# A change to a kernel

A Trainium2 kernel in raw Bass. Each change is traced through the code before it is run; then its result is given, and at the end why.

## The inputs

From the reference program:

~~~python
kernel_name = 'mk_adj_resnorm_d2_adj_r2_be4c98'
~~~

The reference program's inputs, by name, type and shape:

~~~text
x: float32 [64, 128, 512]
adj: float32 [128, 128]
L0_gnn_bias: float32 [128]
L1_gnn_W_lang: float32 [512, 512]
L1_gnn_W_grav: float32 [512, 512]
L1_gnn_W_V: float32 [512, 512]
L1_gnn_W_O: float32 [512, 512]
L1_gnn_gate_logit: float32 []
L1_gnn_log_sigma: float32 []
~~~

## The kernel

This version passes the check below. Parts that the changes do not touch are left out, as marked.

~~~python
import math
from contextlib import ExitStack
import concourse.bass as bass
from concourse import mybir
F32 = mybir.dt.float32
F16 = mybir.dt.float16
BF16 = mybir.dt.bfloat16
I32 = mybir.dt.int32
ALU = mybir.AluOpType
ACT = mybir.ActivationFunctionType
AX = mybir.AxisListType
P = 128
EXPONENT = 0x7F800000
def wait(eng, sem, value):
    if not isinstance(value, int) or value > 0:
        eng.wait_ge(sem, value)
def build(nc, x, adj, bias, wlT, wgT, wv, woT, gate, log_sigma, out):
    B, L, NODES = x.shape
    assert L == P and NODES % P == 0
    KB = NODES // P
# ... lines 21 to 25 left out
    STEP = 1.0 / (0.3476 * (NODES - 1))
    CB = 4
    NC = B // CB
    LG = P // CB
    CL = L // LG
# ... lines 31 to 36 stand in the diff
    XW_DOWN, U_DOWN, VO_DOWN, V_DOWN = 2.0 ** -17, 2.0 ** -8, 2.0 ** -22, 2.0 ** -8
    M_DOWN, HALF_DOWN = 2.0 ** -16, 2.0 ** -6
    ALPHA = 1.0 / (X_UP * W_UP * XW_DOWN * A_UP)
    Z_UNIT = 1.0 / (H_UP * W_UP) / math.sqrt(M_DOWN * U_DOWN)
    BETA = 1.0 / (H_UP * W_UP * W_UP * VO_DOWN * W_UP * V_DOWN * K_UP)
    TAKEN, SELF, PAD, ABOVE = -1e30, -2e30, -3e30, 1e20
    NORM_EPS, LN_EPS, ROW_EPS = 1e-12, 1e-5, 1e-8
    x_chunk = x.rearrange("(c b) (g l) n -> c (b g) l n", b=CB, g=LG)
    x_group = x.rearrange("(g b) l n -> g l b n", b=GB)
    out_group = out.rearrange("(g b) l n -> g l b n", b=GB)
    with ExitStack() as ctx:
        def sb(name, shape, dt=F32):
            return ctx.enter_context(nc.sbuf_tensor(name, shape, dt))
        def sem(name):
            return ctx.enter_context(nc.semaphore(name))
        bank01 = [ctx.enter_context(nc.psum_tensor(f"bank{i}", [P, 512], F32)) for i in range(2)]
        pair23 = ctx.enter_context(nc.psum_tensor("pair23", [P, 2, 512], F32))
        bank = bank01 + [pair23[:, i, :] for i in range(2)]
        bank += [ctx.enter_context(nc.psum_tensor(f"bank{i}", [P, 512], F32)) for i in range(4, 8)]
        first_bank = bank[0:GB]
        cross_ps = [bank[4][:, 0:P], bank[1][:, 3 * P:4 * P], bank[2][:, 2 * P:3 * P], bank[3][:, P:2 * P]]
        ident = sb("ident", [P, P])
        ones = sb("ones", [P, P])
# ... lines 60 to 67 stand in the diff
        adj_sb = sb("adj_sb", [P, P])
        adj_h = sb("adj_h", [P, P], F16)
        adj_l = sb("adj_l", [P, P], F16)
        bias_c = sb("bias_c", [P, 1])
# ... lines 72 to 78 stand in the diff
        pw = sb("pw", [P, 8])
        ipw = sb("ipw", [P, 8])
        vo_scale = sb("vo_scale", [P, 4])
        vo_magn = sb("vo_magn", [P, KB + 1])
        vo_top = sb("vo_top", [KB, 1])
# ... lines 84 to 107 left out
        KIB = 1024
        arena = sb("arena", [P, 198 * KIB // 4])
# ... lines 110 to 122 left out
        TILES = B * L // P
        xn_h = at(0, [TILES, NODES], F16)
        xn_l = at(64 * KIB, [TILES, NODES], F16)
        xc = [at(k * KIB, [CL, NODES]) for k in (128, 136, 144, 152, 176, 184)]
        sq = [at(k * KIB, [CL // 2, NODES]) for k in (160, 164)]
        S = at(176 * KIB, [KB, NODES])
        work = at(184 * KIB, [KB, NODES + 8])
        ssum = [at((193 + 2 * i) * KIB - KIB // 2, [NODES]) for i in range(2)]
# ... lines 131 to 148 left out
        A = work[:, :, 0:NODES]
# ... lines 150 to 155 left out
        dinv_rep = rinv_rep[:]
        cross = rinv_rep
# ... lines 158 to 172 left out
        HALF = GB // 2
# ... lines 174 to 187 left out
        names = """consts_made picks_made const_steps small_in
            first_half sq_ready half_summed ssum_ready nrm_ps nrm_in nrm_ready rinv_made rinv_ready spread_ps xn_ready xn_h_ready xn_l_ready gram_ps cross_out gram_full
# ... lines 190 to 202 left out
        x_loaded = [sem(f"x_loaded{i}") for i in range(SLOTS)]
        def three(pe, dst, ah, al, bh, bl, start, stop):
            pe.matmul(dst, ah, bh, start=start, stop=False)
            pe.matmul(dst, ah, bl, start=False, stop=False)
            return pe.matmul(dst, al, bh, start=False, stop=stop)
        def per_item(c):
            return c.unsqueeze(2).broadcast_to([P, GB, P])
        def for_items(m):
            return m.unsqueeze(1).broadcast_to([P, GB, P])
        E_ORDER = list(reversed(range(KB)))
        block = ctx.enter_context(nc.Block())
        @block.sync
# ... lines 215 to 221 stand in the diff
            sp.dma_start(bias_c[:], bias).then_inc(s["small_in"], 16)
            sp.dma_start(gate_c[:], gate.broadcast_to([P, 1])).then_inc(s["small_in"], 16)
            sp.dma_start(ls_c[:], log_sigma.broadcast_to([P, 1])).then_inc(s["small_in"], 16)
            for c in range(SLOTS, NC):
# ... lines 226 to 232 stand in the diff
            sp.wait_ge(s["xn_l_ready"], (NC - 2) * CL)
            sp.dma_start(w_raw[3], woT.rearrange("(k p) e -> p k e", p=P)).then_inc(s["w_in3"], 16)
            sp.wait_ge(s["w_l_ready"], 1)
            sp.dma_start(first_x, x_group[0]).then_inc(s["w_in2"], 16)
            sp.wait_ge(s["gram_ps"], 4)
# ... lines 238 to 248 left out
            def turn_k(g):
                sp.wait_ge(s["kT_l_ready"], g + 1)
                wait(sp, s["out_ps"], g * GB)
                sp.dma_start_transpose(kT, k_parts.rearrange("p b n -> p (b n)")).then_inc(s["kT_in"], 16)
            def turn_h(g, slot):
                items = g * GB - GB
                wait(sp, s["v_ps"], items)
# ... lines 256 to 260 left out
            def inverses_along(g):
# ... lines 262 to 264 left out
                sp.dma_start(rn_row.rearrange("p b n -> p (b n)"),
                             rn_dram.rearrange("(o n) b -> o (n b)", o=1).broadcast_to([P, N4])).then_inc(s["rn_in"], 16)
# ... lines 267 to 285 left out
                sp.dma_start(out_group[NG - 1][:, b, :], y2[:, b, :]).then_inc(s["stored"], 16)
            sp.wait_ge(s["stored"], 16 * (NG - 1 + GB))
        @block.gpsimd
        def _(pool):
# ... lines 290 to 302 stand in the diff
                               pattern=[[-1, P]], channel_multiplier=1).then_inc(s["consts_made"], 1)
            pool.iota(rank_i[:], [[1, 8 * ROUNDS]], channel_multiplier=0).then_inc(s["rank_made"], 1)
            pool.wait_ge(s["rank_made"], 1)
# ... lines 306 to 312 stand in the diff
                               base=0, pattern=[[-1, P]], channel_multiplier=1).then_inc(s["picks_made"], 1)
            pool.affine_select(out=ident_neg, in_=ident_neg, compare_op=ALU.not_equal, fill=-1.0, base=0,
                               pattern=[[-1, P]], channel_multiplier=1).then_inc(s["picks_made"], 1)
            for c in range(NC):
                if c == 2:
                    pool.wait_ge(s["small_in"], 64)
                    pool.affine_select(out=mask[:], in_=adj_sb[:], compare_op=ALU.not_equal, fill=0.0, base=0,
                                       pattern=[[-1, P]], channel_multiplier=1).then_inc(s["consts_made"], 1)
                for t in range(CL):
                    pool.wait_ge(s["xn_h_ready"], c * CL + t + 1)
                    pool.tensor_tensor(xn_l[:, c * CL + t, :], xc[c % SLOTS][:, t, :], xn_h[:, c * CL + t, :],
                                       ALU.subtract).then_inc(s["xn_l_ready"], 1)
            def low(dst, raw, hi, pieces, done):
                n = dst.shape[1]
                for i in range(pieces):
                    mine = slice(i * n // pieces, (i + 1) * n // pieces)
                    last = pool.tensor_tensor(dst[:, mine, :], raw[:, mine, :], hi[:, mine, :], ALU.subtract)
# ... lines 330 to 332 left out
            for i in range(2):
                pool.wait_ge(s["w_h_ready"], i + 1)
                low(blocks(vo_l[i]), blocks(w_raw[2 + i]), blocks(vo_h[i]), 8, s["w_l_ready"])
# ... lines 336 to 338 left out
            low(blocks(first_x_l), blocks(first_x), blocks(first_x_h), 8, s["x_l_ready"])
            for b in range(GB):
                pool.wait_ge(s["xw_h_ready"], b + 1)
                low(xw_l[:, b, :, :], first_xw[:, b, :, :], xw_h[:, b, :, :], 2, s["xw_l_ready"])
            def upper_low(n, i):
                pool.wait_ge(s["w_h_ready"], 3 + n)
                pool.wait_ge(s["w_l_ready"], 2 + n)
                low(u_l[i], u_raw[i], u_h[i], BLOCKS // 2, s["w_l_ready"])
# ... lines 347 to 351 left out
            low(blocks(w3_l), blocks(vo_raw), blocks(w3_h), 8, s["w_l_ready"])
            def x_low(g, items):
                for b in items:
                    pool.wait_ge(s["x_up_ready"], g * GB - 2 * GB + (b + 1))
                    pool.wait_ge(s["x_h_ready"], g * GB + (b + 1))
                    low = pool.tensor_tensor(x_l[:, b, :], x_up[:, b, :], x_h[:, b, :], ALU.subtract)
                low.then_inc(s["x_l_ready"], 1)
# ... lines 359 to 370 left out
            body(NG - 2, (NG - 2) % 2, False, True)
        @block.tensor
        def _(pe):
            pe.wait_ge(s["consts_made"], 1)
# ... lines 375 to 397 stand in the diff
            def gram(c, rows, first=False, last=False, ts=range(CL)):
                for t in ts:
                    for r in rows:
                        o = bass.ds(c * CL + t, 1) if not isinstance(c, int) else slice(c * CL + t, c * CL + t + 1)
# ... lines 402 to 404 left out
                        end = last and t == CL - 1
                        mine, right = slice(r * P, (r + 1) * P), slice((r + 1) * P, NODES)
                        if not begin or r == 0:
                            cross_product(r, xh, xl, start=(begin and r == 0), stop=(end and r == 0))
                        mm = pe.matmul(bank[r][:, 0:NODES - r * P], xh[:, mine], xh[:, r * P:], start=begin,
# ... lines 410 to 412 left out
                        if r < KB - 1:
                            pe.matmul(bank[r][:, P:NODES - r * P], xh[:, mine], xl[:, right], start=False, stop=False)
                            mm = pe.matmul(bank[r][:, P:NODES - r * P], xl[:, mine], xh[:, right], start=False,
                                           stop=end)
                        if end:
                            mm.then_inc(s["gram_ps"], 1)
            def finish_diagonal(r):
                pe.wait_ge(s["cross_out"], r + 1)
                pe.matmul(bank[r][:, 0:P], ident[:], cross[:, r, :], start=False, stop=False, skip_group_check=True)
                pe.matmul(bank[r][:, 0:P], cross[:, r, :], ident[:], start=False, stop=True,
                          skip_group_check=True).then_inc(s["gram_full"], 1)
            def turn(dst, i, j):
                return pe.transpose(dst, S[:, i, j * P:(j + 1) * P], ident[:])
# ... lines 426 to 447 stand in the diff
                    c = j * 2 + u
                    spread(c + 1, (u + 1) % 2)
                    rows_01(c, u % 2, 0)
                    rows_01(c, u % 2, 1)
                    item_sums(c + 2, u % 2)
                    rows_01(c, u % 2, 2)
                    rows_01(c, u % 2, 3)
            for c in range(NC - 2, NC):
                if c + 1 < NC:
                    spread(c + 1, (c + 1) % 2)
                for t in range(CL):
                    rows_01(c, c % 2, t, last=(c == NC - 1))
# ... lines 460 to 462 left out
            gram(0, range(2, KB), ts=range(2, CL))
# ... lines 464 to 470 left out
            gram(1, range(2, KB), ts=range(1, CL))
            def needs_along(pair):
                pe.wait_ge(s["need_ready"], pair + 1)
                for t in range(2):
                    mm = pe.transpose(bank[6][0:1, t * P:(t + 1) * P], guess[:, 5, t:t + 1], ident[:])
                mm.then_inc(s["most_ready"], 1)
            for c in range(2, NC):
                if c < NC - 1:
# ... lines 479 to 482 left out
                if c == 3:
                    pe.wait_ge(s["magn_ready"], 4)
                    pe.wait_ge(s["magn_x"], 2)
                    pe.transpose(bank[4][0:8, 0:P], magn[:], ident[:]).then_inc(s["magn_all_ready"], 1)
# ... lines 487 to 493 left out
            def project_x(g, b, xh, xl, to=None):
                dst = bank[b] if to is None else to
                for k in range(KB):
                    mm = three(pe, dst[:, k * P:(k + 1) * P],
                               xh[:, b, k * P:(k + 1) * P], xl[:, b, k * P:(k + 1) * P],
                               adj_h[:], adj_l[:], start=True, stop=True)
                mm.then_inc(s["xw_ps"], 1)
            def turn_weight(i, j, ks=range(KB)):
# ... lines 502 to 504 left out
                wait(pe, s["wn_out"], n - 1)
                for k in ks:
                    mm = pe.matmul(bank[4 + j % 2][:, k * P:(k + 1) * P], w_raw[i][:, k, j * P:(j + 1) * P],
                                   ident_w[i], start=(k == 0), stop=(k == KB - 1), skip_group_check=True)
                if ks[-1] == KB - 1:
                    mm.then_inc(s["wn_ps"], 1)
# ... lines 511 to 523 left out
            def vo_product(d):
# ... lines 525 to 527 left out
                for f in range(KB):
                    mm = three(pe, bank[d][:], vo_h[0][:, f, d * P:(d + 1) * P], vo_l[0][:, f, d * P:(d + 1) * P],
                               vo_h[1][:, f, :], vo_l[1][:, f, :], start=(f == 0), stop=(f == KB - 1))
                mm.then_inc(s["vo_ps"], 1)
# ... lines 532 to 536 left out
            def upper_product(i, d):
# ... lines 538 to 542 left out
                for j in range(KB):
                    mm = three(pe, u_bank[i][d][:, 0:NODES - d * P],
                               wn_h[i][:, j, d * P:(d + 1) * P], wn_l[i][:, j, d * P:(d + 1) * P],
                               wn_h[i][:, j, d * P:], wn_l[i][:, j, d * P:], start=(j == 0), stop=(j == KB - 1))
                mm.then_inc(s["m_ps"], 1)
            def project_ahead(g):
                pe.wait_ge(s["x_l_ready"], g + 1)
                wait(pe, s["k_ready"], g - 1)
                if isinstance(g, int) and g == 1:
                    pe.wait_ge(s["u_out"], 2 * (2 * KB - 1))
                for b in range(GB):
                    if b == HALF and isinstance(g, int) and g == 2:
                        pe.wait_ge(s["kT_l_ready"], 1)
                    project_x(g, b, x_h, x_l, bank[4 + b])
            def mix_nodes(g, b, ks=range(KB)):
                if ks[0] == 0:
                    if isinstance(g, int) and g == 0:
                        pe.wait_ge(s["vo_out"], b + 1)
                    pe.wait_ge(s["xw_l_ready"], g * GB + (b + 1))
                    wait(pe, s["zl_l_ready"], g * GB - GB + (b + 1) if not isinstance(g, int) or g > 0 else 0)
                for k in ks:
                    if isinstance(g, int) and g == 0 and b == 0:
                        pe.wait_ge(s["an_l_ready"], k + 1)
                    mm = three(pe, bank[b][:], xw_h[:, b, k, :], xw_l[:, b, k, :],
                               an_h[:, k, :], an_l[:, k, :], start=(k == 0), stop=(k == KB - 1))
                if ks[-1] == KB - 1:
                    mm.then_inc(s["mix_ps"], 1)
            def first_turn(b):
                pe.wait_ge(s["h_ready"], b + 1)
                for k in range(KB):
                    mm = pe.transpose(bank[b][:, k * P:(k + 1) * P], h[0][:, b, k * P:(k + 1) * P], ident[:])
                mm.then_inc(s["hT_ps"], 1)
            def project_z(g, slot, i, freed, done):
                for n, e in enumerate(E_ORDER):
                    wait(pe, freed[0], freed[1] + (n + 1))
                    for k in range(e + 1):
                        block = UPPER[k] + e - k
                        mm = three(pe, bank[n][:], u_h[i][:, block, :], u_l[i][:, block, :],
                                   hT_h[slot][:, k, :, :], hT_l[slot][:, k, :, :], start=(k == 0), stop=(k == e))
                    mm.then_inc(done, 1)
            def half_products(i, slot, done):
                for b in range(GB):
                    for e in range(KB):
                        mm = three(pe, bank[4 + i][:, b * P:(b + 1) * P], z_h[i][:, e, b, :], z_l[i][:, e, b, :],
                                   hT_h[slot][:, e, b, :], hT_l[slot][:, e, b, :], start=(b == 0 and e == 0),
                                   stop=(b == GB - 1 and e == KB - 1))
                mm.then_inc(done, 1)
            def add_turned(i, done):
                for b in range(GB):
                    mine = bank[4 + i][:, b * P:(b + 1) * P]
                    pe.matmul(mine, half_h[i][:, b, :], ident_up[:], start=False, stop=False, skip_group_check=True)
                    mm = pe.matmul(mine, half_l[i][:, b, :], ident_up[:], start=False, stop=(b == GB - 1),
                                   skip_group_check=True)
                mm.then_inc(done, 1)
# ... lines 597 to 604 left out
            def value_products(slot, b, ks):
                for k in ks:
                    mm = three(pe, bank[b][:], hT_h[slot][:, k, b, :], hT_l[slot][:, k, b, :],
                               w3_h[:, k, :], w3_l[:, k, :], start=(k == 0), stop=(k == KB - 1))
                if ks[-1] == KB - 1:
                    mm.then_inc(s["v_ps"], 1)
            def turn_k(g):
                pe.wait_ge(s["k_ready"], g + 1)
                for b in range(GB):
                    mm = pe.transpose(bank[6][:, b * P:(b + 1) * P], k_mix[:, b, :], ident[:])
                mm.then_inc(s["kT_ps"], 1)
# ... lines 616 to 619 left out
            def body(g, slot, has_second):
                if isinstance(g, int) and g == 0:
# ... lines 622 to 624 left out
                if isinstance(g, int) and g == 0:
# ... lines 626 to 628 left out
                if isinstance(g, int) and g == 0:
# ... lines 630 to 649 left out
                if has_second and not (isinstance(g, int) and g == 0):
# ... lines 651 to 694 left out
            def degrees(rows):
                for i in rows:
                    pe.wait_ge(s["A_ready"], i + 1)
                    for k in range(KB):
                        mm = pe.matmul(bank[7][:, k:k + 1], A[:, i, k * P:(k + 1) * P], ones[:, 0:1],
                                       start=(i == 0 and k == 0), stop=(i == KB - 1 and k == KB - 1),
                                       skip_group_check=True)
                if rows[-1] == KB - 1:
                    mm.then_inc(s["deg_ps"], 1)
# ... lines 704 to 723 left out
            for k in range(KB):
                mm = pe.transpose(bank[6][:, k * P:(k + 1) * P], dinv_rep[:, k, :], ident[:])
            mm.then_inc(s["dinv_ps"], 1)
# ... lines 727 to 734 left out
            pe.transpose(bank[7][0:KB, 0:P], vo_magn[:, 0:KB], ident[:]).then_inc(s["vo_turned"], 1)
# ... lines 736 to 758 left out
        def _(act):
            act.preload_act_table_set("sqrt_and_others")
            def square(c, half):
                if c == 0 and half == 0:
# ... lines 763 to 785 stand in the diff
                for t in range(ts[0], ts[-1] + 1, n):
                    act.wait_ge(s["xn_ready"], c * CL + t + n)
                    act.activation(xn_h[:, c * CL + t:c * CL + t + n, :], xc[c % SLOTS][:, t:t + n, :],
# ... lines 789 to 817 stand in the diff
            for n, i in enumerate((1, 0)):
                act.wait_ge(s[f"w_in{i}"], 16)
                wait(act, s["magn_ready"], n)
                act.activation(squares, w_raw[i], ACT.Square, accum_out=magn[:, i:i + 1]).then_inc(s["magn_ready"], 1)
# ... lines 822 to 824 left out
            act.wait_ge(s["xn_l_ready"], NC * CL)
# ... lines 826 to 828 left out
            def deviation(pair):
                act.wait_ge(s["var_ready"], pair + 1)
                act.activation(guess[:, 3, :], guess[:, 3, :], ACT.Sqrt).then_inc(s["deviation_ready"], 1)
            def fill_out(dst, src, scale=1.0):
                act.activation(dst, src, ACT.Copy, scale=scale).then_inc(s["work_23_ready"], 1)
            act.wait_ge(s["S_turned"], 3)
            for dst, src in ((S[:, 1, 0:P], bank[7][:, 0:P]), (S[:, 2, 0:2 * P], bank[5][:, 0:2 * P]),
                             (S[:, 3, 0:2 * P], bank[6][:, 0:2 * P])):
                act.activation(dst, src, ACT.Copy).then_inc(s["S_ready"], 1)
# ... lines 838 to 841 left out
            act.activation(squares2, w_raw[2], ACT.Square, accum_out=magn[:, 2:3]).then_inc(s["magn_ready"], 1)
            deviation(0)
            act.wait_ge(s["magn_ready"], 3)
            act.activation(squares2[:, 0, 0:P], adj_sb[:], ACT.Square,
                           accum_out=magn[:, 4:5]).then_inc(s["magn_ready"], 1)
            act.wait_ge(s["scale_steps"], 2)
            act.activation(magn_top[:], magn_top[:], ACT.Sqrt).then_inc(s["roots_made"], 1)
            act.wait_ge(s["roots_made"], 1)
            act.activation(magn_diag[:], ident[0:8, 0:8], ACT.Copy, scale=magn_top[:]).then_inc(s["roots_made"], 1)
# ... lines 851 to 867 left out
            def x_high(g, slot, loads, items):
                act.wait_ge(s[f"x_in{slot}"], loads * 16)
                wait(act, s["xw_ps"], g * GB)
# ... lines 871 to 913 left out
            def vo_out(d):
# ... lines 915 to 917 left out
                act.activation(vo_squares[:, d, :], vo_raw[:, d, :], ACT.Square,
                               accum_out=vo_magn[:, d:d + 1]).then_inc(s["vo_magn_ready"], 1)
# ... lines 920 to 959 left out
            act.activation(deg_t[:], deg_m[:], ACT.Sqrt).then_inc(s["roots_made"], 1)
# ... lines 961 to 975 left out
            def first_roots(g, n):
                act.wait_ge(s["stats_ready"], g * 2 + (n + 1))
                mine = slice(n * HALF, (n + 1) * HALF)
                act.activation(ln1[:, 1, mine], mv[:, mine, 1], ACT.Ln, bias=eps_c[:]).then_inc(s["ln1_log"], 1)
                act.wait_ge(s["ln1_log"], g * 2 + (n + 1))
                act.activation(ln1[:, 2, mine], ln1[:, 1, mine], ACT.Exp, scale=-0.5).then_inc(s["ln1_exp"], 1)
            def first_norm(g, slot, b):
# ... lines 983 to 987 left out
                wait(act, s["hT_in"], g * TURNED - TURNED)
# ... lines 989 to 1000 left out
            def k_gravity(g, turned):
                act.wait_ge(s["cf_ready"], g + 1)
                wait(act, s["kT_in"], turned)
# ... lines 1004 to 1006 left out
            def body(g, slot, has_second, has_previous, loads=0):
# ... lines 1008 to 1018 left out
                if isinstance(g, int) and g == 0:
# ... lines 1020 to 1038 left out
                wait(act, s["graph_steps"], g * 4)
# ... lines 1040 to 1070 left out
            def last_body(g, slot):
# ... lines 1072 to 1092 left out
                for n in range(2):
                    mine = slice(n * HALF, (n + 1) * HALF)
                    act.wait_ge(s["ln2_var"], g + n + 1)
                    act.activation(ln2[:, 1, mine], ln2[:, 0, mine], ACT.Ln).then_inc(s["ln2_log"], 1)
                    act.wait_ge(s["ln2_log"], g + n + 1)
                    act.activation(ln2[:, 2, mine], ln2[:, 1, mine], ACT.Exp, scale=-0.5).then_inc(s["ln2_exp"], 1)
# ... lines 1099 to 1137 left out
            with act.Fori(0, NG // 2 - 2) as j:
                for t in (1, 2):
                    body(j * 2 + t, t % 2, True, True, j + (t // 2 + 2))
            body(NG - 3, (NG - 3) % 2, True, True, NG // 2)
            body(NG - 2, (NG - 2) % 2, False, True)
# ... lines 1143 to 1197 stand in the diff
            dve.wait_ge(s["consts_made"], 4)
            dve.wait_ge(s["w_in3"], 16)
            dve.scalar_tensor_tensor(squares2, w_raw[3], 1.0, w_raw[3], ALU.mult, ALU.mult,
                                     accum_out=magn[:, 3:4]).then_inc(s["magn_x"], 1)
            def fill_work(r, done):
# ... lines 1203 to 1207 left out
            def x_low(g, slot, items):
                for b in items:
                    dve.wait_ge(s["x_h_ready"], g * GB + (b + 1))
                    low = dve.scalar_tensor_tensor(x_l[:, b, :], xg[slot][:, b, :], up[:, 5:6], x_h[:, b, :], ALU.mult,
                                                   ALU.subtract)
                if items[-1] == GB - 1:
                    low.then_inc(s["x_l_ready"], 1)
# ... lines 1215 to 1220 left out
            MEAN, D, VAR, DEV, HIGH, NEED, LEFT, COUNT, PACE, T = range(10)
            C, U = T + COUNTS, T + 2 * COUNTS
            def pick(pair, n, between=lambda step: None):
# ... lines 1224 to 1261 left out
                for i in range(COUNTS):
                    dve.wait_ge(ps, n)
                    for t in range(2):
                        dve.tensor_scalar(tally[:, t, :], w[t][:, 0:NODES], g(T + i)[:, t:t + 1], 0.0, ALU.is_gt, ALU.add,
                                          accum_out=g(C + i)[:, t:t + 1]).then_inc(ps, 1)
# ... lines 1267 to 1286 left out
                for t in range(2):
                    dve.tensor_scalar(tally[:, t, :], w[t][:, 0:NODES], g(HIGH)[:, t:t + 1], 0.0, ALU.is_gt, ALU.add,
                                      accum_out=g(COUNT)[:, t:t + 1]).then_inc(ps, 1)
# ... lines 1290 to 1298 left out
                for t in range(2):
                    dve.tensor_scalar(cut[:, t, :], rank[:], g(NEED)[:, t:t + 1], PAD, ALU.is_ge,
# ... lines 1301 to 1361 left out
            def scales(step):
# ... lines 1363 to 1373 left out
                dve.reciprocal(ipw[:], pw[:]).then_inc(ss, 1)
# ... lines 1375 to 1378 left out
                for i in range(2):
                    dve.tensor_scalar(ident_w[i], ident[:], up[:, i:i + 1], None, ALU.mult).then_inc(s["scale_ready"], 1)
# ... lines 1381 to 1383 left out
            for r in range(2, KB):
                mine = slice(r * P, (r + 1) * P)
                dve.wait_ge(s["S_ready"], 4 + r)
                dve.tensor_tensor(work[:, r, mine], S[:, r, mine], self_mark[:], ALU.add).then_inc(filled, 1)
# ... lines 1388 to 1395 left out
            dve.reciprocal(deg_t[:], deg_t[:]).then_inc(ds_, 1)
# ... lines 1397 to 1405 left out
            dve.tensor_copy(dinv_rep, dinv[:].unsqueeze(2).broadcast_to([P, KB, P])).then_inc(s["dinv_ready"], 1)
# ... lines 1407 to 1414 left out
            dve.reciprocal(c1(D_INV), c1(D_POW)).then_inc(ds_, 1)
# ... lines 1416 to 1430 left out
            cs = s["col_steps"]
            dve.scalar_tensor_tensor(c1(ALPHA_C), c1(D_POW), ALPHA, c1(D_POW), ALU.mult, ALU.mult).then_inc(cs, 1)
            dve.wait_ge(cs, 1)
# ... lines 1434 to 1453 left out
            def residual(g, slot, b):
                dve.wait_ge(s["mix_ps"], g * GB + (b + 1))
                dve.wait_ge(s["x_biased"], g * GB - GB + 2 + (b + 1))
                if isinstance(g, int) and g < 2:
                    wait(dve, s["h_ready"], g * (b + 1))
# ... lines 1459 to 1471 left out
            def first_factors(g, n):
                mine = slice(n * HALF, (n + 1) * HALF)
                steps, before = s["ln1_steps"], g * 6 + n * 3
                dve.wait_ge(s["stats_ready"], g * 2 + (n + 1))
                dve.tensor_scalar(ln1[:, 0, mine], mv[:, mine, 1], LN_EPS, None, ALU.add).then_inc(s["ln1_var"], 1)
# ... lines 1477 to 1481 left out
                dve.tensor_tensor(ln1[:, 4, mine], ln1[:, 3, mine], ln1[:, 2, mine], ALU.mult).then_inc(steps, 1)
# ... lines 1483 to 1519 left out
            def body(g, slot, has_second, has_previous):
# ... lines 1521 to 1549 left out
                dve.tensor_tensor(diag_g, gg, for_items(ident[:]), ALU.mult).then_inc(s["dg_ready"], 1)
# ... lines 1551 to 1558 left out
                dve.tensor_tensor(diag_l, gl, for_items(ident[:]), ALU.mult).then_inc(s["nl_steps"], 1)
# ... lines 1560 to 1578 left out
                dve.reciprocal(cf[:, 6, :], cf[:, 6, :]).then_inc(fs, 1)
# ... lines 1580 to 1601 left out
                dve.reciprocal(cf[:, 5, :], cf[:, 4, :]).then_inc(fs, 1)
# ... lines 1603 to 1644 left out
            def last_moments(g, n):
                mine = slice(n * HALF, (n + 1) * HALF)
# ... lines 1647 to 1651 left out
                dve.tensor_scalar(ln2[:, 0, mine], mv2[:, mine, 1], LN_EPS, None, ALU.add).then_inc(s["ln2_var"], 1)
            def last_factors(g, n):
# ... lines 1654 to 1659 left out
                dve.tensor_tensor(ln2[:, 4, mine], ln2[:, 3, mine], ln2[:, 2, mine], ALU.mult).then_inc(steps, 1)
# ... lines 1661 to 1667 left out
            def last_body(g, slot):
# ... lines 1669 to 1685 left out
                dve.tensor_tensor(diag_l, gl, for_items(ident[:]), ALU.mult).then_inc(s["nl_steps"], 1)
# ... lines 1687 to 1701 left out
                dve.tensor_tensor(diag_l, for_items(ident[:]), per_item(nl[:, 5, :]), ALU.mult).then_inc(s["rn_spread"], 1)
# ... lines 1703 to 1715 left out
                dve.reciprocal(cf[:, 6, :], cf[:, 6, :]).then_inc(gs, 1)
# ... lines 1717 to 1842 left out
~~~

## The check

Each version is built for the chip and then run in the instruction-level simulator with its race detector on. The run must end, and the outputs must be finite and agree with the reference within bounds. A version can fail by a data race, a semaphore race, a deadlock, NaN or inf, wrong values, a read of memory that it has not written, or a refusal by the build. The simulator fills memory that was never written with NaN and refuses most reads of bytes that still belong to an earlier tile.

## Change 1, to the kernel above

~~~diff
--- before.py
+++ after.py
@@ -31,6 +31,12 @@
     SLOTS = 6
     assert NG % 2 == 0 and NG >= 4 and NC % 2 == 0 and NC > SLOTS + 2
     N4 = GB * P
+    FB = CB // 2
+    FG = P // FB
+    NU = NC + 1
+    assert FG * CL // 2 == L
+    def items_of(u):
+        return FB if u < 2 else CB
     X_HAT = 2.0 ** 12
     S_SCALE = 1.0 / (X_HAT * X_HAT * B)
     X_UP, W_UP, A_UP, H_UP, K_UP = 2.0 ** 13, 2.0 ** 14, 2.0 ** 12, 1.0, 2.0 ** 14
@@ -60,8 +66,9 @@
         ident_up = sb("ident_up", [P, P], F16)
         rn_dram = nc.dram_tensor("rn_dram", [P, GB], F32, kind="Internal").ap()
         item_of = sb("item_of", [P, CB])
-        sqn = sb("sqn", [P, KB, CB])
-        rinv = sb("rinv", [P, KB, CB])
+        item_of_half = sb("item_of_half", [P, FB])
+        sqn = sb("sqn", [P, KB * CB])
+        rinv = sb("rinv", [P, KB * CB])
         rinv_rep = sb("rinv_rep", [P, KB, P])
         self_mark = sb("self_mark", [P, P])
         mask = sb("mask", [P, P])
@@ -72,7 +79,7 @@
         eps_c = sb("eps_c", [P, 1])
         gate_c = sb("gate_c", [P, 1])
         ls_c = sb("ls_c", [P, 1])
-        chunk_max = sb("chunk_max", [P, NC])
+        chunk_max = sb("chunk_max", [P, NU])
         magn = sb("magn", [P, 8])
         magn_top = sb("magn_top", [8, 1])
         magn_diag = sb("magn_diag", [8, 8])
@@ -215,7 +222,8 @@
         def _(sp):
             for half in range(2):
                 mine = slice(half * CL // 2, (half + 1) * CL // 2)
-                sp.dma_start(xc[0][:, mine, :], x_chunk[0][:, mine, :]).then_inc(s["first_half"] if half == 0 else x_loaded[0], 16)
+                rows = x[half * FB:(half + 1) * FB].rearrange("b (g l) n -> (b g) l n", g=FG)
+                sp.dma_start(xc[0][:, mine, :], rows).then_inc(s["first_half"] if half == 0 else x_loaded[0], 16)
             for c in range(1, SLOTS):
                 sp.dma_start(xc[c], x_chunk[c]).then_inc(x_loaded[c], 16)
             sp.dma_start(adj_sb[:], adj).then_inc(s["small_in"], 16)
@@ -226,7 +234,7 @@
                 sp.wait_ge(s["xn_l_ready"], (c - SLOTS + 1) * CL)
                 sp.dma_start(xc[c % SLOTS], x_chunk[c]).then_inc(x_loaded[c % SLOTS], 16)
             sp.dma_start(w_raw[1], wgT.rearrange("(k p) e -> p k e", p=P)).then_inc(s["w_in1"], 16)
-            sp.wait_ge(s["ssum_ready"], NC)
+            sp.wait_ge(s["ssum_ready"], NU)
             sp.dma_start(w_raw[0], wlT.rearrange("(k p) e -> p k e", p=P)).then_inc(s["w_in0"], 16)
             sp.wait_ge(s["xn_l_ready"], (NC - 3) * CL)
             sp.dma_start(w_raw[2], wv.rearrange("(k p) e -> p k e", p=P)).then_inc(s["w_in2"], 16)
@@ -290,13 +298,14 @@
             cs = s["const_steps"]
             pool.memset(ident[:], 0.0).then_inc(cs, 1)
             pool.memset(item_of[:], 1.0).then_inc(cs, 1)
+            pool.memset(item_of_half[:], 1.0).then_inc(cs, 1)
             pool.memset(ones[:], 1.0).then_inc(cs, 1)
             pool.memset(ident_up[:], 0.0).then_inc(cs, 1)
             pool.memset(self_mark[:], 0.0).then_inc(cs, 1)
             pool.memset(magn[:], 1.0).then_inc(cs, 1)
             pool.memset(ident_neg, 0.0).then_inc(cs, 1)
             pool.memset(eps_c[:], LN_EPS).then_inc(cs, 1)
-            pool.wait_ge(cs, 8)
+            pool.wait_ge(cs, 9)
             pool.affine_select(out=ident[:], in_=ident[:], compare_op=ALU.not_equal, fill=1.0, base=0,
                                pattern=[[-1, P]], channel_multiplier=1).then_inc(s["consts_made"], 1)
             pool.affine_select(out=self_mark[:], in_=self_mark[:], compare_op=ALU.not_equal, fill=SELF, base=0,
@@ -306,7 +315,11 @@
             pool.tensor_copy(rank[:], rank_i[:]).then_inc(s["rank_made"], 1)
             pool.affine_select(out=item_of[:], in_=item_of[:], compare_op=ALU.is_ge, fill=0.0, base=0,
                                pattern=[[-LG, CB]], channel_multiplier=1).then_inc(cs, 1)
-            pool.wait_ge(cs, 9)
+            pool.affine_select(out=item_of_half[:], in_=item_of_half[:], compare_op=ALU.is_ge, fill=0.0, base=0,
+                               pattern=[[-FG, FB]], channel_multiplier=1).then_inc(cs, 1)
+            pool.wait_ge(cs, 11)
+            pool.affine_select(out=item_of_half[:], in_=item_of_half[:], compare_op=ALU.is_ge, fill=0.0, base=FG - 1,
+                               pattern=[[FG, FB]], channel_multiplier=-1).then_inc(s["picks_made"], 1)
             pool.affine_select(out=item_of[:], in_=item_of[:], compare_op=ALU.is_ge, fill=0.0, base=LG - 1,
                                pattern=[[LG, CB]], channel_multiplier=-1).then_inc(s["consts_made"], 1)
             pool.affine_select(out=ident_up[:], in_=ident_up[:], compare_op=ALU.not_equal, fill=1.0 / HALF_DOWN,
@@ -375,23 +388,34 @@
             def keep_warm(n):
                 for i in range(n):
                     pe.matmul(bank[4][:, 0:P], ones[:], ident[:], start=True, stop=True)
-            keep_warm(16)
+            keep_warm(10)
             pe.wait_ge(s["consts_made"], 3)
-            pe.wait_ge(s["picks_made"], 2)
+            pe.wait_ge(s["picks_made"], 3)
+            def half_sums(u):
+                pe.wait_ge(s["ssum_ready"], u + 1)
+                wait(pe, s["nrm_in"], u)
+                for k in range(KB):
+                    mm = pe.matmul(bank[7][:, k * FB:(k + 1) * FB], ssum[u][:, k * P:(k + 1) * P], item_of_half[:],
+                                   start=True, stop=True)
+                mm.then_inc(s["nrm_ps"], 1)
             def item_sums(c, slot):
-                pe.wait_ge(s["ssum_ready"], c + 1)
-                wait(pe, s["nrm_in"], c)
+                pe.wait_ge(s["ssum_ready"], c + 2)
+                pe.wait_ge(s["nrm_in"], c + 1)
                 for k in range(KB):
                     mm = pe.matmul(bank[7][:, k * CB:(k + 1) * CB], ssum[slot][:, k * P:(k + 1) * P], item_of[:],
                                    start=True, stop=True)
                 mm.then_inc(s["nrm_ps"], 1)
+            def spread_to(dst):
+                for k in range(KB):
+                    mm = pe.transpose(dst[:, k * P:(k + 1) * P], rinv_rep[:, k, :], ident[:])
+                mm.then_inc(s["spread_ps"], 1)
+            def half_spread(u):
+                pe.wait_ge(s["rinv_ready"], u + 1)
+                spread_to(bank[5 + u])
             def spread(c, slot):
-                pe.wait_ge(s["rinv_ready"], c + 1)
-                wait(pe, s["xn_ready"], c * CL - CL)
-                for k in range(KB):
-                    mm = pe.transpose(bank[5 + slot][:, k * P:(k + 1) * P],
-                                      rinv_rep[:, k, :], ident[:])
-                mm.then_inc(s["spread_ps"], 1)
+                pe.wait_ge(s["rinv_ready"], c + 2)
+                pe.wait_ge(s["xn_ready"], CL // 2 if isinstance(c, int) and c == 1 else c * CL - CL)
+                spread_to(bank[6 - slot])
             def cross_product(r, xh, xl, start, stop):
                 mine = slice(r * P, (r + 1) * P)
                 pe.matmul(cross_ps[r], xh[:, mine], xl[:, mine], start=start, stop=stop, skip_group_check=True)
@@ -426,22 +450,24 @@
             def rows_01(c, slot, t, first=False, last=False):
                 pe.wait_ge(s["xn_l_ready"], c * CL + (t + 1))
                 gram(c, (0, 1), first=first, last=last, ts=range(t, t + 1))
-            item_sums(0, 0)
-            keep_warm(9)
-            spread(0, 0)
-            item_sums(1, 1)
-            keep_warm(4)
+            half_sums(0)
+            keep_warm(3)
+            half_sums(1)
+            half_spread(0)
+            keep_warm(8)
+            half_spread(1)
             rows_01(0, 0, 0, first=True)
             rows_01(0, 0, 1)
+            item_sums(1, 1)
+            rows_01(0, 0, 2)
+            rows_01(0, 0, 3)
             spread(1, 1)
             item_sums(2, 0)
-            rows_01(0, 0, 2)
-            rows_01(0, 0, 3)
             rows_01(1, 1, 0)
+            rows_01(1, 1, 1)
             spread(2, 0)
-            rows_01(1, 1, 1)
+            rows_01(1, 1, 2)
             item_sums(3, 1)
-            rows_01(1, 1, 2)
             rows_01(1, 1, 3)
             with pe.Fori(0, (NC - 4) // 2) as j:
                 for u in (2, 3):
@@ -763,23 +789,25 @@
                     act.wait_ge(s["first_half"], 16)
                 else:
                     act.wait_ge(x_loaded[c % SLOTS], 16 * (c // SLOTS + 1))
-                if c == 0 and half == 1:
-                    act.activation(pair23[:, 0, :], xc[0][:, 2, :], ACT.Square).then_inc(s["first_half"], 1)
-                    act.activation(pair23[:, 1, :], xc[0][:, 3, :], ACT.Square).then_inc(s["sq_ready"], 1)
+                if c == 0:
+                    act.activation(sq[half], xc[0][:, half * CL // 2:(half + 1) * CL // 2, :],
+                                   ACT.Square).then_inc(s["sq_ready"], 1)
                 elif half == 0:
-                    wait(act, s["ssum_ready"], c - 1)
+                    act.wait_ge(s["ssum_ready"], max(c, 2))
                     act.activation(sq[c % 2], xc[c % SLOTS][:, 0:CL // 2, :], ACT.Square).then_inc(s["sq_ready"], 1)
                 else:
-                    wait(act, s["ssum_ready"], c)
+                    act.wait_ge(s["ssum_ready"], c + 1)
                     act.activation(pair23[:], xc[c % SLOTS][:, CL // 2:, :], ACT.Square).then_inc(s["sq_ready"], 1)
-            def root(c):
-                act.wait_ge(s["nrm_in"], c + 1)
-                act.activation(sqn[:], sqn[:], ACT.Sqrt).then_inc(s["nrm_ready"], 1)
-            def repeat(c):
-                act.wait_ge(s["rinv_made"], c + 1)
-                wait(act, s["spread_ps"], c)
-                act.activation(rinv_rep[:].rearrange("p k (b g) -> p (k b) g", b=CB),
-                               rinv[:].rearrange("p k b -> p (k b)").unsqueeze(2).broadcast_to([P, KB * CB, LG]),
+            def root(u):
+                n = KB * items_of(u)
+                act.wait_ge(s["nrm_in"], u + 1)
+                act.activation(sqn[:, 0:n], sqn[:, 0:n], ACT.Sqrt).then_inc(s["nrm_ready"], 1)
+            def repeat(u):
+                n, times = KB * items_of(u), P // items_of(u)
+                act.wait_ge(s["rinv_made"], u + 1)
+                wait(act, s["spread_ps"], u)
+                act.activation(rinv_rep[:].rearrange("p k (b g) -> p (k b) g", g=times),
+                               rinv[:, 0:n].unsqueeze(2).broadcast_to([P, n, times]),
                                ACT.Copy).then_inc(s["rinv_ready"], 1)
             def high(c, ts):
                 n = 1 if c < 2 else len(ts)
@@ -789,29 +817,38 @@
                                    ACT.Copy).then_inc(s["xn_h_ready"], n)
             square(0, 0)
             square(0, 1)
+            root(0)
+            repeat(0)
             square(1, 0)
-            root(0)
+            root(1)
+            high(0, range(0, 1))
             square(1, 1)
-            repeat(0)
+            repeat(1)
+            high(0, range(1, 2))
+            high(0, range(2, CL))
+            root(2)
             square(2, 0)
-            high(0, range(0, CL // 2))
+            repeat(2)
             square(2, 1)
-            root(1)
-            for c in range(1, NC):
-                repeat(c)
+            high(1, range(0, CL // 2))
+            square(3, 0)
+            root(3)
+            square(3, 1)
+            for c in range(2, NC):
+                repeat(c + 1)
                 high(c - 1, range(CL // 2, CL))
                 if c + 2 < NC:
                     square(c + 2, 0)
                     square(c + 2, 1)
                 high(c, range(0, CL // 2))
                 if c + 1 < NC:
-                    root(c + 1)
+                    root(c + 2)
             high(NC - 1, range(CL // 2, CL))
             def s_out(dst, src):
                 act.activation(dst, src, ACT.Copy, scale=S_SCALE).then_inc(s["S_ready"], 1)
             def cross_out(r):
                 act.wait_ge(s["gram_ps"], r + 1)
-                act.wait_ge(s["spread_ps"], NC)
+                act.wait_ge(s["spread_ps"], NU)
                 act.activation(cross[:, r, :], cross_ps[r], ACT.Copy).then_inc(s["cross_out"], 1)
             act.wait_ge(s["consts_made"], 4)
             act.wait_ge(s["xn_l_ready"], (NC - SLOTS + 1) * CL)
@@ -1143,55 +1180,59 @@
             last_body(NG - 1, (NG - 1) % 2)
         @block.vector
         def _(dve):
+            def half_squares(u):
+                dve.wait_ge(s["sq_ready"], u + 1)
+                dve.tensor_tensor(ssum[u], sq[u][:, 0, :], sq[u][:, 1, :], ALU.add).then_inc(s["ssum_ready"], 1)
             def sum_squares(c):
                 low = sq[c % 2]
-                if c == 0:
-                    dve.wait_ge(s["sq_ready"], 1)
-                    dve.tensor_tensor(low[:, 0, :], low[:, 0, :], low[:, 1, :], ALU.add).then_inc(s["half_summed"], 1)
-                    dve.wait_ge(s["first_half"], 17)
-                    dve.wait_ge(s["half_summed"], 1)
-                    dve.tensor_tensor(low[:, 0, :], pair23[:, 0, :], low[:, 0, :],
-                                      ALU.add).then_inc(s["half_summed"], 1)
-                    dve.wait_ge(s["sq_ready"], 2)
-                    dve.wait_ge(s["half_summed"], 2)
-                    dve.tensor_tensor(ssum[0], pair23[:, 1, :], low[:, 0, :], ALU.add).then_inc(s["ssum_ready"], 1)
-                    return
                 dve.wait_ge(s["sq_ready"], 2 * c + 2)
                 dve.tensor_tensor(low[:, 0, :], pair23[:, 0, :], low[:, 0, :], ALU.add).then_inc(s["half_summed"], 1)
                 dve.tensor_tensor(pair23[:, 1, :], pair23[:, 1, :], low[:, 1, :], ALU.add).then_inc(s["half_summed"], 1)
-                dve.wait_ge(s["half_summed"], 2 * c + 2)
-                wait(dve, s["nrm_ps"], c - 1)
+                dve.wait_ge(s["half_summed"], 2 * c)
+                dve.wait_ge(s["nrm_ps"], max(c, 2))
                 dve.tensor_tensor(ssum[c % 2], pair23[:, 1, :], low[:, 0, :], ALU.add).then_inc(s["ssum_ready"], 1)
-            def squared_norms(c):
-                dve.wait_ge(s["nrm_ps"], c + 1)
-                wait(dve, s["rinv_made"], c)
-                dve.tensor_scalar(sqn[:].rearrange("p k b -> p (k b)"), bank[7][:, 0:KB * CB], NORM_EPS * NORM_EPS,
-                                  0.0, ALU.max, ALU.max, accum_out=chunk_max[:, c:c + 1]).then_inc(s["nrm_in"], 1)
-            def inverse_norms(c):
-                dve.wait_ge(s["nrm_ready"], c + 1)
-                wait(dve, s["rinv_ready"], c)
-                dve.reciprocal(rinv[:], sqn[:]).then_inc(s["rinv_made"], 1)
-            def normalise(c):
-                dve.wait_ge(s["spread_ps"], c + 1)
+            def squared_norms(u):
+                n = KB * items_of(u)
+                dve.wait_ge(s["nrm_ps"], u + 1)
+                wait(dve, s["rinv_made"], u)
+                dve.tensor_scalar(sqn[:, 0:n], bank[7][:, 0:n], NORM_EPS * NORM_EPS,
+                                  0.0, ALU.max, ALU.max, accum_out=chunk_max[:, u:u + 1]).then_inc(s["nrm_in"], 1)
+            def inverse_norms(u):
+                n = KB * items_of(u)
+                dve.wait_ge(s["nrm_ready"], u + 1)
+                wait(dve, s["rinv_ready"], u)
+                dve.reciprocal(rinv[:, 0:n], sqn[:, 0:n]).then_inc(s["rinv_made"], 1)
+            def normalise(c, rows=range(CL)):
+                u = c + 1 if c else rows[0] * 2 // CL
+                dve.wait_ge(s["spread_ps"], u + 1)
                 n = 1 if c < 2 else CL // 2
-                for t in range(0, CL, n):
+                for t in range(rows[0], rows[-1] + 1, n):
                     dve.scalar_tensor_tensor(xc[c % SLOTS][:, t:t + n, :], xc[c % SLOTS][:, t:t + n, :], X_HAT,
-                                             bank[5 + c % 2][:].unsqueeze(1).broadcast_to([P, n, NODES]),
+                                             bank[5 + u % 2][:].unsqueeze(1).broadcast_to([P, n, NODES]),
                                              ALU.mult, ALU.mult).then_inc(s["xn_ready"], n)
-            sum_squares(0)
+            half_squares(0)
             squared_norms(0)
+            half_squares(1)
             inverse_norms(0)
+            squared_norms(1)
+            normalise(0, range(0, 1))
+            inverse_norms(1)
+            normalise(0, range(1, 2))
             sum_squares(1)
-            normalise(0)
-            squared_norms(1)
-            for c in range(1, NC):
-                inverse_norms(c)
+            normalise(0, range(2, CL))
+            squared_norms(2)
+            inverse_norms(2)
+            sum_squares(2)
+            normalise(1)
+            squared_norms(3)
+            for c in range(2, NC):
+                inverse_norms(c + 1)
                 if c + 1 < NC:
                     sum_squares(c + 1)
                 normalise(c)
                 if c + 1 < NC:
-                    squared_norms(c + 1)
-            dve.wait_ge(s["nrm_in"], NC)
+                    squared_norms(c + 2)
+            dve.wait_ge(s["nrm_in"], NU)
             dve.tensor_reduce(magn[:, 5:6], chunk_max[:], AX.X, ALU.max).then_inc(s["magn_x"], 1)
             dve.wait_ge(s["xn_l_ready"], NC * CL)
             dve.memset(work[:, :, NODES:], PAD).then_inc(s["work_ready"], 1)
~~~

### Trace

1. Hunks in order.
- Constants: FB, FG, NU, `items_of`.
- Buffers: `item_of_half` added, `sqn`/`rinv` flattened, `chunk_max` widened to NU.
- SP: chunk 0 loads by item pair; the `w_raw[0]` load waits for NU.
- Pool: one memset and two selects added; `const_steps` 9 and 11, `picks_made` 3.
- PE: `half_sums`, `half_spread`, new indices in `item_sums`/`spread`, bank `6 - slot`, new prologue order, warm-up counts.
- ACT: squares of chunk 0 go to `sq[half]`; `root`/`repeat` go by unit; new order; `cross_out` waits for NU.
- DVE: `half_squares`, unit indices, new order, final `nrm_in` wait NU.

2. Sizes. `xn_h` spans 64 KiB with 512 fp16 columns, so B = 64. Then KB = 4, NC = 16, LG = 32, CL = 4, FB = 2, FG = 64, NU = 17. The assert gives 64*4//2 = 128 = L. Buffer growth is a few bytes plus padding.

3. Load. `x[half * FB:...]` viewed as `(b g) l n` has b stride 65536 and g stride 1024, and 64*1024 = 65536, so the partitions merge. The shape is [128,2,512], equal to `xc[0][:, mine, :]`. Do later readers need the old row order? The gram sums over all partitions and tiles, so only the scale per row matters. Partition p now holds item p//64 of its half. The late phase reloads x through `x_group`.

4. Pool. There are nine memsets and `wait_ge(cs, 9)`. The two first selects bring cs to 11 before the second selects. The selects keep p-64i >= 0 and 63+64i-p >= 0, which is item p//64. This is a read-after-write of the same tile, guarded by `wait_ge(cs, 11)`. `consts_made` still counts ident, self_mark, item_of, mask. `picks_made` gets half, ident_up and ident_neg, three in all, and PE waits for 3. Any further `const_steps` or `picks_made` waits would be in left-out lines.

5. Operands. `half_sums` writes `bank[7][:, 2k:2k+2]`, so 8 columns, and `squared_norms(0)` reads 0:8. `rinv_rep` viewed with g = 64 is [P,8,64], and `rinv[:, 0:8]` broadcasts to the same. For later units n = 16 and times = 32, the old form. Each start=True clears bits and not data, as the Trainium skill's PSUM page states, so the neighbouring columns stay.

6. Squares and sums. `sq[0]`, `sq[1]` at 160 and 164 KiB are 4 KiB each; `ssum` sits at 192.5 and 194.5 KiB, above xc[5], which ends at 192. sq_ready: chunk 0 gives 1 and 2, chunk c ends at 2c+2. ssum_ready: the halves give 1, 2, chunk c gives c+2.
- square(1,0) overwrites sq[1], last read by `half_squares(1)`: it waits for 2.
- square(3,0) waits for 3 = chunk 1 summed.
- square(c,1) waits for c+1 = chunk c-1 summed, so pair23 is free.
- half_summed after chunk c is 2c, and the wait is 2c. The old 17 on `first_half` left together with its increment and wait.

7. ssum reuse. Chunk 1 overwrites ssum[1] after nrm_ps 2 (`half_sums(1)`). Chunk 2 overwrites ssum[0] after 2, where 1 suffices. Chunk 3 overwrites ssum[1] after 3 (`item_sums(1)`). Chunk 15 waits for 15 = item_sums(13). Closed by `wait_ge(s["nrm_ps"], max(c, 2))`.

8. Bank 7 and the norm chain. `half_sums(1)` waits for nrm_in 1; `item_sums(c)` waits for c+1, the read of unit c. `squared_norms(u)` waits for rinv_made u, so sqn is no longer read. `inverse_norms(u)` waits for rinv_ready u, and `repeat(u)` for spread_ps u. Each value is the previous unit's completion.

9. Banks 5 and 6. Does the spread of chunk 1 overwrite bank 5 under chunk 0's reader? Unit 2 goes to bank[6-1] = 5. Its last reader is `normalise(0, range(0,1))` and `range(1,2)`, both with u = 0, ending at xn_ready 2, which is the wait `CL // 2`. Chunk 2 writes bank 6, last read by tiles 2 and 3 (u = rows[0]*2//4 = 1), and waits for 4. Chunk 3 writes bank 5, last read by chunk 1 at 8, and waits for 12-4 = 8. In the Fori, `c + 1` starts at 3, so the special case is not needed. The reader uses 5+(c+1)%2, the same as 6-c%2. No two engines share a bank here without a wait between them.

10. Prologue progress.
- A square(0,0), square(0,1); D half_squares(0); P half_sums(0); D squared_norms(0), half_squares(1); A root(0); D inverse_norms(0); A repeat(0), square(1,0) on ssum 2.
- P half_sums(1); D squared_norms(1); A root(1); P half_spread(0); D normalise tile 0, inverse_norms(1) (nrm_ready 2, rinv_ready 1), tile 1.
- A high tile 0, square(1,1) gives sq 4, repeat(1) on rinv_made 2 and spread 1; P half_spread(1). D sum_squares(1) gives ssum 3, then tiles 2, 3.
- A high to tile 3; Pool gives xn_l 4. P rows 0, 1, then item_sums(1) gives nrm_ps 3. D squared_norms(2); A root(2); D inverse_norms(2).
- A square(2,0), repeat(2), square(2,1) on ssum 3, sq 6. D sum_squares(2) gives ssum 4. P spread(1) gives spread 3. D normalise(1). P item_sums(2); D squared_norms(3) gives nrm_in 4.
- A high(1, 0..1), square(3,0), root(3), square(3,1) on ssum 4. No cycle.

11. Middle and end. At c = 2, D inverse_norms(3) lets A repeat(3), high(1, 2..3); P rows(1,0), rows(1,1), spread(2) on rinv 4. D sum_squares(3) needs sq 8, present, and gives ssum 5. P rows(1,2) on xn_l 7, item_sums(3) on ssum 5, nrm_in 4; D squared_norms(4); A root(4). P's Fori c = 2 then needs rinv_ready 5, which repeat(4) gives without needing that spread (spread 4 is done). item_sums(4) needs ssum 6, and sq 10 came from square(4,1) on ssum 5. The pattern repeats. At the end item_sums(15) and spread(15) are issued: nrm_ps, nrm_in and spread_ps all reach 17. `chunk_max` has all 17 columns written, and `wait_ge(s["nrm_in"], NU)` precedes the reduce.

12. Left-out lines that might still wait with NC. PE's later gram into banks 2, 3 needs pair23 free: PE itself waited for ssum_ready 17 in item_sums(15). PE's later use of banks 5 to 7 comes after rows_01(15,..,3), whose xn_l_ready 64 implies every normalise and every read of bank 7. `cross` overwrites rinv_rep after spread_ps 17. The `w_raw[0]` load waits for ssum 17, after the last read of sq. The reload of xc[0] for chunk 6 waits for xn_l 4, after all readers.

13. Values. Transposing rinv_rep gives row p the inverse of item p//64 for the halves, matching step 3. The maximum over 17 columns covers the same items. The gram differs only in summation order.

14. No fault was found. The riskiest access is PE's write of bank 5 for chunk 1 while chunk 0 is half normalised. It is closed by `pe.wait_ge(s["xn_ready"], CL // 2 if isinstance(c, int) and c == 1 else c * CL - CL)`. What remains is a wait in left-out lines, or rounding at the top-k pick. The forecast is a pass.

Verdict before the run: it passes the check (chance of passing: 90 in 100).

### Result

The version passed the check.

## Why change 1 passed

A near version failed with a data race:

~~~text
RaceCondition: Single-core race (core 0)
WRITE(arena) without proper synchronization with prior op WRITE(arena) that updates w_in0 to 16, but this WRITE only waited on w_in0 >= 0. The prior op is SDMA packets on HWDGE queue of SP (qSPDynamicHW) engines 0,1,2,3,4,5,6,7,8,9,10,11,12,13,14,15 (#22 on engine 0).
Prior Instruction I-85 :  SP DMACopy wait:S[ssum_ready]>=16 out=[dt.float32@arena_set+40960:[[50688, 128], [512, 4], [1, 512]]] in=[dt.float32@in_w_lang_t_set:[[512, 128], [65536, 4], [1, 512]]] queue=qSPDynamicHW mode=Copy oob_is_err=True cce_op=AluOpType.bypass single_packet=False ant_dge_precooked=True  update:S[w_in0]+=16
[cut]
~~~

From that version to this one:

~~~diff
--- before.py
+++ after.py
@@ -235,5 +235,5 @@
                 sp.dma_start(xc[c % SLOTS], x_chunk[c]).then_inc(x_loaded[c % SLOTS], 16)
             sp.dma_start(w_raw[1], wgT.rearrange("(k p) e -> p k e", p=P)).then_inc(s["w_in1"], 16)
-            sp.wait_ge(s["ssum_ready"], NC)
+            sp.wait_ge(s["ssum_ready"], NU)
             sp.dma_start(w_raw[0], wlT.rearrange("(k p) e -> p k e", p=P)).then_inc(s["w_in0"], 16)
             sp.wait_ge(s["xn_l_ready"], (NC - 3) * CL)
@@ -832,11 +832,13 @@
             square(2, 1)
             high(1, range(0, CL // 2))
+            square(3, 0)
             root(3)
+            square(3, 1)
             for c in range(2, NC):
+                repeat(c + 1)
                 high(c - 1, range(CL // 2, CL))
-                repeat(c + 1)
-                if c + 1 < NC:
-                    square(c + 1, 0)
-                    square(c + 1, 1)
+                if c + 2 < NC:
+                    square(c + 2, 0)
+                    square(c + 2, 1)
                 high(c, range(0, CL // 2))
                 if c + 1 < NC:
~~~

Chunk 0 is now summed in two halves, so `ssum_ready` ends at NU = 17 and the value 16 means only that chunk 14 is summed. The final counts of the semaphores that now go by unit (`ssum_ready`, `spread_ps` and `nrm_in` among them) had to move with it, while `xn_l_ready` still ends at `NC * CL`.

The near version kept `sp.wait_ge(s["ssum_ready"], NC)` before the `w_raw[0]` load. Its message prints `wait:S[ssum_ready]>=16` and a destination at arena element 40960. Times 4 bytes that is 163840, or 160 KiB, and the load covers 8 KiB per partition, exactly `sq[0]` and `sq[1]`.

At 16, chunk 15 is still open. `square(15, 0)` waits only for 15 and writes `sq[1]`, and `sum_squares(15)` writes `low[:, 0, :]` there. One of these is likely the unsynchronised WRITE; the message does not name it.

With NU the load waits for the final add of chunk 15, which itself waits for `half_summed` 30, so all uses of `sq` are over. The rule, from the message: a write needs proper synchronization with an earlier DMA write to the same memory.

The other hunk moves the squares one chunk earlier and `repeat(c + 1)` ahead of `high`, but leaves their waits as they were, so it does not order them against the load. Banks 5 and 6, `ssum`, `sqn` and `rinv_rep` are each guarded by a count that names the previous reader. Chip behaviour: not run.

The trace in hindsight. The forecast was right. Step 12 holds the line that the near run proves decisive: "The `w_raw[0]` load waits for ssum 17, after the last read of sq." Steps 6 to 11 recount correctly: sq 2c+2, ssum c+2, half_summed 2c, banks 5 and 6 by unit, final counts of 17. 

Step 14 named bank 5 as the riskiest access; that access is sound, but the near fault lay at the `w_raw[0]` load instead. That `w_raw[0]` shares bytes with `sq` rested on left-out lines; the message's offset 40960 now confirms it. The pass settles, for the simulator, the doubts about unseen waits and about rounding at the pick.

To carry over. When a change splits one unit of a counted loop and so raises a semaphore's final count, recheck every wait that used the old final count as "all done", above all a DMA that reuses the loop's scratch bytes.
